# A change to a kernel

A Trainium2 kernel in raw Bass. Each change is traced through the code before it is run; then its result is given, and at the end why.

## The inputs

From the reference program:

~~~python
kernel_name = 'mk_prb_d1_jaxref_r4_b799e8'
~~~

The reference program's inputs, by name, type and shape:

~~~text
L0_attn_x: float32 [16, 1024, 256]
L0_attn_Wq: float32 [256, 256]
L0_attn_bq: float32 [256]
L0_attn_Wk: float32 [256, 256]
L0_attn_bk: float32 [256]
L0_attn_Wv: float32 [256, 256]
L0_attn_bv: float32 [256]
L0_attn_Wo: float32 [256, 256]
L0_attn_bo: float32 [256]
L0_attn_token_positions: int32 [512]
L0_ffn_W_fc: float32 [1024, 256]
L0_ffn_W_proj: float32 [256, 1024]
~~~

## The kernel

This version passes the check below. Parts that the changes do not touch are left out, as marked.

~~~python
from contextlib import ExitStack
import numpy as np
import concourse.bass as bass
from concourse import mybir
F32, F32R, BF16, I32 = mybir.dt.float32, mybir.dt.float32r, mybir.dt.bfloat16, mybir.dt.int32
ALU, ACT, AX = mybir.AluOpType, mybir.ActivationFunctionType, mybir.AxisListType
P = 128
B, S, D = 16, 1024, 256
H, DK, F = 16, 16, 1024
NF = DK // 2
THETA, LN_EPS, SCALE = 10000.0, 1e-5, 1.0 / DK ** 0.5
BETA, THRESHOLD, STEPS = 0.9, 1.0, 5
NT = S // P
G = 512
NG = S // G
KD = D // P
NFT = F // P
NTILE = H // 2
NQUAD = H // 4
VW = DK + 1
BOUND_HALF = 131 / 256
GAP_LIMIT = 64.0 / SCALE
MASKED = -1e30
UNITS = [(0, 0), (3, 0), (2, 0), (1, 0), (0, 1), (7, 1), (6, 1), (5, 1), (4, 1), (1, 1), (2, 1), (3, 1)]
assert sorted(UNITS) == [(kt, g) for kt in range(NT) for g in range(NG) if (g + 1) * G > kt * P]
NU = len(UNITS)
NUNIT = NQUAD * NU
GROUP_END = [n for n in range(NU) if n + 1 == NU or UNITS[n + 1][1] != UNITS[n][1]]
DIAG = [kt // (G // P) == g for kt, g in UNITS]
ND = sum(DIAG)
LAG = 2
NPB = 3
NSLOT = 2
def first_query(kt, g):
    return max(kt * P, g * G)
def width(n):
    kt, g = UNITS[n % NU]
    return (g + 1) * G - first_query(kt, g)
def diag_before(n):
    return n // NU * ND + sum(DIAG[:n % NU])
NFC = NG * NFT
FRONT = 4
MLP_END = NUNIT - 8
def mlp_halves():
    items = [item for i in range(FRONT, NFC) for item in ((0, i), (1, i - 1))] + [(1, NFC - 1)]
    halves = [(c, i, half) for c, i in items for half in range(2)]
    total, done, steps, taken = sum(width(n) for n in range(MLP_END)), 0, [], 0
    for n in range(NUNIT + LAG):
        done += width(n) if n < MLP_END else 0
        upto = len(halves) * done // total
        steps.append(halves[taken:upto])
        taken = upto
    return steps
def spike_thresholds():
    f = np.float32
    def count(y):
        mem, spikes = f(0), 0
        for _ in range(STEPS):
            reset = f(mem - f(THRESHOLD) > 0)
            mem = f(f(f(BETA) * mem + y) - reset * f(THRESHOLD))
            spikes += bool(mem - f(THRESHOLD) > 0)
        return spikes
    edges = []
    for n in range(1, STEPS + 1):
        lo, hi = f(0), f(2)
# ... lines 66 to 71 left out
def layer_kernel(nc, x, wqk, bqk, wv, bv, wfc, wproj, wo, bo, tables, consts, out):
    edges = spike_thresholds()
    with ExitStack() as ctx:
        KB = 1024
        arena_at = (nc.sbuf_base + 31) // 32 * 32
        ctx.enter_context(nc.sbuf_tensor("arena", [P, 28 * KB // 4], F32))
        def shared(name, shape, dt, at):
            return nc.alloc_sbuf_tensor_at(name, shape, dt, offset=arena_at + at)
        def sb(name, shape, dt=F32):
            return ctx.enter_context(nc.sbuf_tensor(name, shape, dt))
        probs = [shared(f"probs{i}", [P, 4, G], F32, 8 * KB * i) for i in range(NPB)]
        planes = [shared(f"planes{i}", [P, 2, 2, G], F32R, 8 * KB * i) for i in range(2)]
        rot = [shared(f"rot{i}", [P, 2, G], F32, (16 + 4 * i) * KB) for i in range(2)]
        rot_b = shared("rot_b", [P, 2, G], F32, 24 * KB)
        wqk_in = shared("wqk_in", [P, KD, 4 * P], F32, 0)
        wv_in = shared("wv_in", [P, KD, D], F32, 4 * KB)
        wfc_in = shared("wfc_in", [P, KD, F], F32, 8 * KB)
        wproj_in = shared("wproj_in", [P, NFT, D], F32, 16 * KB)
        xn_at = (nc.sbuf_base + 31) // 32 * 32
        xn = sb("xn", [P, NT, D])
        squares = nc.alloc_sbuf_tensor_at("squares", [P, 4, 2, G], BF16, offset=xn_at)
        h_sq, h_hi, h_lo = ([sb(f"{n}{i}", [P, G], dt) for i in range(2)]
                            for n, dt in (("h_sq", F32), ("h_hi", F32R), ("h_lo", F32R)))
        count = sb("count", [P, G])
        q_stack = sb("q_stack", [P, NTILE, S], F32R)
        k_stack = sb("k_stack", [P, NTILE, S], F32R)
        wqk_hi, wqk_lo = sb("wqk_hi", [P, KD, 4 * P], F32R), sb("wqk_lo", [P, KD, 4 * P], F32R)
# ... lines 99 to 105 left out
        resid = sb("resid", [P, NT, D])
        attn = sb("attn", [P, KD, S])
        numer_at = (nc.sbuf_base + 31) // 32 * 32
        numer = sb("numer", [P, S])
        shift = nc.alloc_sbuf_tensor_at("shift", [64, S], F32R, offset=numer_at)
        own_qk = nc.alloc_sbuf_tensor_at("own_qk", [P, NG, 2, G], BF16, offset=numer_at)
        denom = sb("denom", [64, P])
        recip_at = (nc.sbuf_base + 31) // 32 * 32
# ... lines 114 to 126 left out
        recip_dram = nc.dram_tensor("recip_dram", [KD, H // KD, S], F32, kind="Internal").ap()
        pair = [ctx.enter_context(nc.psum_tensor(f"pair{i}", [P, 2, G], F32)) for i in range(4)]
        pv_bank, fc_bank, proj_bank = pair[2][:, 0, :], pair[2][:, 1, :], pair[3]
        xT_bank = (pair[2][:, 1, :], pair[3][:, 0, :], pair[3][:, 1, :], pair[2][:, 1, :])
        v_bank = (pair[1][:, 0, :], pair[1][:, 1, :], pair[2][:, 0, :], pair[2][:, 1, :])
        QK_PAIR = (0, 1, 3, 0)
        def sem(name):
            return ctx.enter_context(nc.semaphore(name))
# ... lines 135 to 138 left out
        rstd_done, xn_done, xb_done = sem("rstd_done"), sem("xn_done"), sem("xb_done")
        xT_ps, xT_hi_done, xT_lo_done = sem("xT_ps"), sem("xT_hi_done"), sem("xT_lo_done")
        qk_ps, rot_done, rot_sum = sem("qk_ps"), sem("rot_done"), sem("rot_sum")
        plane_hi, plane_lo, sq_done = sem("plane_hi"), sem("plane_lo"), sem("sq_done")
        stacked = [sem("stacked0"), sem("stacked1")]
# ... lines 144 to 146 left out
        own_done, norm_ps, norm_used, gap_done, gap_max, flag_done = (
            sem(n) for n in ("own_done", "norm_ps", "norm_used", "gap_done", "gap_max", "flag_done"))
        max_ps, max_done, max_step = sem("max_ps"), sem("max_done"), sem("max_step")
        shift_done, shift_in = sem("shift_done"), sem("shift_in")
        fc_ps, relu_done, sq_h, h_hi_done, h_lo_done, proj_done = (
            sem(n) for n in ("fc_ps", "relu_done", "sq_h", "h_hi_done", "h_lo_done", "proj_done"))
        spike_step, resid_done = sem("spike_step"), sem("resid_done")
# ... lines 154 to 157 left out
        denom_in, recip_done = sem("denom_in"), sem("recip_done")
        recip_out, recip_in, attn_done = sem("recip_out"), sem("recip_in"), sem("attn_done")
        NMAX = H * NT
        STACK_DMAS = 2 * 3 * 2
        HALVES = mlp_halves()
        STEPS_ALL = range(NUNIT + LAG)
        CONTRACTED = {i: n for n in STEPS_ALL for c, i, half in HALVES[n] if c and half}
        XT_AT = {NUNIT - 2 + n: n for n in range(4)}
        assert max(CONTRACTED.values()) < NUNIT - 6 and LAG == 2
        SPIKES_AT = {CONTRACTED[g * NFT + NFT - 1] + a: (g, a) for g in range(NG) for a in range(2)}
        GROUP_ENDS = {q * NU + n + LAG: (q, g) for q in range(NQUAD) for g, n in enumerate(GROUP_END)}
        STATS_AT, ROOT_AT, XN_AT, BO_AT = 4, 14, 18, 6
        INVERT_AT, DIVIDE_AT = 2 * NU + LAG + 3, 2 * NU + LAG + 9
        stood = sem("stood")
        def alone(eng, s, value):
            eng.wait_ge(s, value)
            eng.sem_inc(stood, 1)
        block = ctx.enter_context(nc.Block())
        @block.sync
        def _(sp):
            for dst, src in ((wqk_in, wqk), (wv_in, wv), (wfc_in, wfc), (wproj_in, wproj)):
                sp.dma_start(dst[:, :, :], src.rearrange("(k p) n -> p k n", p=P)).then_inc(w_in, 16)
            sp.dma_start(const[:, :], consts).then_inc(consts_in, 16)
            sp.dma_start(wo_sb[:, :, :], wo.rearrange("(k p) n -> p k n", p=P)).then_inc(consts_in, 16)
# ... lines 182 to 185 left out
            def load_x(b, last):
                if last is not None:
                    alone(sp, norm_ps, last + 1)
                sp.dma_start(xn[:, :, :], x[b].rearrange("(t p) d -> p t d", p=P)).then_inc(x_in, 16)
            def load_resid(b):
                sp.dma_start(resid[:, :, :], x[b].rearrange("(t p) d -> p t d", p=P)).then_inc(resid_in, 16)
            def stack(b):
                for u in range(4):
                    g, is_k = u // 2, u % 2
                    dst = k_stack if is_k else q_stack
                    buf = planes[u % 2]
                    for lo in range(2):
                        sp.wait_ge(plane_lo if lo else plane_hi, b * 4 + u + 1)
                        for half in range(2):
                            for part in range(3):
                                if lo != (part == (1 if is_k else 2)):
                                    continue
                                for eo in range(2):
                                    row = 64 * half + 16 * part + 8 * eo
                                    sp.dma_start(dst[row:row + NF, :, g * G:(g + 1) * G].bitcast(F32),
                                                 buf[64 * half:64 * half + 64, lo, eo, :].bitcast(F32)
                                                 ).then_inc(stacked[u % 2], 16)
            def store(b):
                for n in range(4):
                    alone(sp, out_done, b * 4 + n + 1)
                    sp.dma_start(out[b].rearrange("(t p) d -> p t d", p=P)[:, 2 * n:2 * n + 2, :],
                                 out_sb[n % 2][:, :, :]).then_inc(out_sent[n % 2], 16)
            def stored(b):
                for s in out_sent:
                    alone(sp, s, (b + 1) * 2 * 16)
            def load_shift(b):
                sp.wait_ge(shift_done, b + 1)
                for half in range(2):
                    for lo in range(2):
                        row = 64 * half + 48 + lo
                        src = 32 * lo + 8 * half
                        sp.dma_start(q_stack[row:row + 1, :, :].bitcast(F32), shift[src:src + 8, :].bitcast(F32)
                                     ).then_inc(shift_in, 16)
            def gather(b):
                for quad in range(NQUAD):
                    k, base = quad // 2, quad % 2 * 64
                    sp.wait_ge(numer_done, (b * NQUAD + quad) * 2 + 2)
                    sp.dma_start(denom[base // 2:base // 2 + 32, :], numer[DK:P:32, :]).then_inc(denom_in, 16)
                    for i in range(4):
                        sp.dma_start(attn[base + DK * i:base + DK * (i + 1), k, :],
                                     numer[32 * i:32 * i + DK, :]).then_inc(numer_in[k], 16)
                    if quad % 2:
                        sp.wait_ge(recip_done, b * KD + k + 1)
                        sp.dma_start(recip_dram[k].rearrange("h (c q) -> (h c) q", q=P), denom[:, :]
                                     ).then_inc(recip_out, 16)
                        alone(sp, recip_out, (b * KD + k + 1) * 16)
                        sp.dma_start(recip_rows[:, :],
                                     recip_dram[k].unsqueeze(1).broadcast_to([H // KD, DK, S])
                                     ).then_inc(recip_in, 16)
# ... lines 240 to 255 left out
        def _(pool):
            def chained(ins):
                ins.then_inc(ln_step, 1)
# ... lines 259 to 262 left out
            LN_OPS = 5
# ... lines 264 to 277 left out
            def add_bo(b):
                pool.wait_ge(resid_in, b * 16 + 16)
                for t in range(NT):
                    ins = pool.tensor_tensor(resid[:, t, :], resid[:, t, :], bo_sb[:, :], ALU.add)
                ins.then_inc(xb_done, 1)
            def add_bv(b):
                for t in range(NT):
                    if t % 2 == 0:
                        pool.wait_ge(v_copied, b * 4 + t // 2 + 1)
                    heads = v_sb[:, t, :, 0:DK]
                    ins = pool.tensor_tensor(heads, heads, bv_sb[:, :].rearrange("p (h d) -> p h d", d=DK), ALU.add)
                ins.then_inc(v_done, 1)
            def rotary(b, last):
                for u in range(4):
                    pool.wait_ge(rot_done, b * 4 + u + 1)
                    pool.tensor_tensor(rot[u % 2][:, :, :], rot[u % 2][:, :, :], rot_b[:, :, :], ALU.add
                                       ).then_inc(rot_sum, 1)
                    if u % 2:
                        if u == 1 and last is not None:
                            pool.wait_ge(numer_in[1], (last + 1) * 2 * 4 * 16)
                            pool.wait_ge(denom_in, (last + 1) * NQUAD * 16)
                        pool.wait_ge(rot_sum, b * 4 + u + 1)
                        pool.tensor_tensor(own_qk[:, u // 2, :, :], rot[0][:, :, :], rot[1][:, :, :], ALU.mult
                                           ).then_inc(own_done, 1)
            def widest_gap(b):
                alone(pool, gap_done, b + 1)
                pool.partition_all_reduce(gap_all[:, :], gap[:, :], H, bass.bass_isa.ReduceOp.max
                                          ).then_inc(gap_max, 1)
            def h_low(b, i):
                if i >= 2:
                    pool.wait_ge(proj_done, b * NFC + i - 1)
                pool.wait_ge(h_hi_done, b * NFC + i + 1)
                pool.tensor_tensor(h_lo[i % 2][:, :], h_sq[i % 2][:, :], h_hi[i % 2][:, :].bitcast(F32),
                                   ALU.subtract).then_inc(h_lo_done, 1)
            def mask(b, n):
                alone(pool, exp_done, (b * NUNIT + n) * 2 + 2)
                view = probs[n % NPB][:, :, 0:P]
                pool.affine_select(view, view, [[0, 4], [1, P]], ALU.is_ge, 0.0, base=0,
                                   channel_multiplier=-1).then_inc(mask_done, 1)
            def projection(b, last):
                rotary(b, last)
                h_low(b, 0)
                add_bv(b)
                widest_gap(b)
                for i in range(1, FRONT):
                    h_low(b, i)
            def attention(b, more):
                for n in STEPS_ALL:
                    for c, i, half in HALVES[n]:
                        if not c and half:
                            h_low(b, i)
                    if n < NUNIT and DIAG[n % NU]:
                        mask(b, n)
                    if n == BO_AT:
                        add_bo(b)
                    if n == ROOT_AT and more:
                        root(b + 1)
# ... lines 335 to 342 left out
        def _(act):
            def high_xT(b, n):
                g, k = n // 2, n % 2
                act.wait_ge(xT_ps, b * 4 + n + 1)
                act.activation(xT_hi[:, k, g * G:(g + 1) * G], xT_bank[n], ACT.Copy).then_inc(xT_hi_done, 1)
            def high_qk(b, u):
                act.wait_ge(rot_sum, b * 4 + u + 1)
                if u >= 2:
                    act.wait_ge(stacked[u % 2], (b * 2 + 1) * STACK_DMAS * 16)
                act.activation(planes[u % 2][:, 0, :, :], rot[u % 2][:, :, :], ACT.Copy).then_inc(plane_hi, 1)
                act.activation(squares[:, u, :, :], rot[u % 2][:, :, :], ACT.Square).then_inc(sq_done, 1)
            def take_v(b, n):
                act.wait_ge(v_ps, b * 4 + n + 1)
                act.activation(v_sb[:, 2 * n:2 * n + 2, :, 0:DK], v_bank[n].rearrange(
                    "p (t h d) -> p t h d", t=2, d=DK), ACT.Copy).then_inc(v_copied, 1)
            def projection(b):
                for u in range(3):
                    high_qk(b, u)
                for n in range(4):
                    take_v(b, n)
                high_qk(b, 3)
            def attention(b, more):
                for n in STEPS_ALL:
                    if n < NUNIT:
                        w = width(n)
                        if n >= NPB:
                            act.wait_ge(pv_done, b * NUNIT + n - NPB + 1)
                        for pr in range(2):
                            m = 2 * n + pr
                            act.wait_ge(scores_ps, b * 2 * NUNIT + m + 1)
                            act.activation(probs[n % NPB][:, 2 * pr:2 * pr + 2, 0:w], pair[m % NSLOT][:, :, 0:w],
                                           ACT.Exp, scale=SCALE).then_inc(exp_done, 1)
                    if more and n in XT_AT:
                        high_xT(b + 1, XT_AT[n])
# ... lines 377 to 385 left out
        def _(dve):
# ... lines 387 to 400 left out
            def statistics(b, t):
                if t == 0:
                    dve.wait_ge(x_in, b * 16 + 16)
                dve.bn_stats(stats[:, t, :], xn[:, t, :]).then_inc(stats_done, 1)
# ... lines 405 to 417 left out
            def normalise(b, t):
                dve.wait_ge(rstd_done, b + 1)
                dve.tensor_scalar(xn[:, t, :], xn[:, t, :], mean[:, t:t + 1], rstd[:, t:t + 1],
                                  ALU.subtract, ALU.mult).then_inc(xn_done, 1)
            def low_xT(b, n):
                g, k = n // 2, n % 2
                cols = slice(g * G, (g + 1) * G)
                dve.wait_ge(xT_hi_done, b * 4 + n + 1)
                dve.tensor_tensor(xT_lo[:, k, cols], xT_bank[n], xT_hi[:, k, cols].bitcast(F32),
                                  ALU.subtract).then_inc(xT_lo_done, 1)
            def rotate(b, u):
                g, is_k = u // 2, u % 2
                cos, sin = (table[:, n, g * G:(g + 1) * G] for n in range(2))
                even, odd = (pair[QK_PAIR[u]][:, eo, :] for eo in range(2))
                e_bias, o_bias = (bqk_sb[:, 2 * is_k + eo:2 * is_k + eo + 1] for eo in range(2))
                neg_o_bias = neg_bqk[:, 2 * is_k + 1:2 * is_k + 2]
                dve.wait_ge(qk_ps, b * 4 + u + 1)
                if u >= 1:
                    dve.wait_ge(rot_sum, b * 4 + u)
                if u >= 2:
                    dve.wait_ge(sq_done, b * 4 + u - 1)
                    dve.wait_ge(own_done, b * NG + 1)
                    dve.wait_ge(plane_lo, b * 4 + u - 1)
                part = rot[u % 2]
                dve.scalar_tensor_tensor(part[:, 0, :], even, e_bias, cos, ALU.add, ALU.mult)
                dve.scalar_tensor_tensor(part[:, 1, :], even, e_bias, sin, ALU.add, ALU.mult)
                dve.scalar_tensor_tensor(rot_b[:, 0, :], odd, neg_o_bias, sin, ALU.subtract, ALU.mult, reverse0=True)
                dve.scalar_tensor_tensor(rot_b[:, 1, :], odd, o_bias, cos, ALU.add, ALU.mult).then_inc(rot_done, 1)
            def low_qk(b, u):
                dve.wait_ge(plane_hi, b * 4 + u + 1)
                dve.tensor_tensor(planes[u % 2][:, 1, :, :], rot[u % 2][:, :, :],
                                  planes[u % 2][:, 0, :, :].bitcast(F32), ALU.subtract).then_inc(plane_lo, 1)
            def invert(b, k):
                dve.wait_ge(denom_in, (b * NQUAD + 2 * k + 2) * 16)
                dve.reciprocal(denom[:, :], denom[:, :]).then_inc(recip_done, 1)
            def divide(b, k):
                dve.wait_ge(numer_in[k], (b + 1) * 2 * 4 * 16)
                dve.wait_ge(recip_in, (b * KD + k + 1) * 16)
                dve.tensor_tensor(attn[:, k, :], attn[:, k, :], recip_rows[:, :], ALU.mult).then_inc(attn_done, 1)
            def finish(b):
                for n in range(4):
                    if n >= 2:
                        dve.wait_ge(out_sent[n % 2], (b * 2 + 1) * 16)
                    dve.wait_ge(wo_ps, b * 4 + n + 1)
                    dve.tensor_tensor(out_sb[n % 2][:, :, :], pair[n // 2][:, n % 2, :].rearrange(
                        "p (t d) -> p t d", d=D), resid[:, 2 * n:2 * n + 2, :], ALU.add).then_inc(out_done, 1)
            def bound(b):
                dve.wait_ge(norm_ps, b + 1)
                dve.tensor_reduce(k_max[:, :], pair[3][64:64 + H, :, :], AX.XY, ALU.max).then_inc(norm_used, 1)
                dve.tensor_reduce(q_gap[:, :], pair[3][32:32 + H, :, :], AX.XY, ALU.max).then_inc(norm_used, 1)
                dve.wait_ge(norm_used, b * 3 + 2)
                dve.scalar_tensor_tensor(gap[:, :], k_max[:, :], BOUND_HALF, q_gap[:, :], ALU.mult, ALU.add
                                         ).then_inc(gap_done, 1)
                dve.tensor_scalar(shift[0:H, :].rearrange("h (g q) -> h g q", q=G), pair[3][0:H, :, :],
                                  k_max[:, 0:1], -BOUND_HALF, ALU.add, ALU.mult).then_inc(norm_used, 1)
            def raise_flag(b):
                dve.wait_ge(gap_max, b + 1)
                dve.tensor_scalar(flag[:, :], gap_all[0:1, :], GAP_LIMIT, None, ALU.is_gt).then_inc(flag_done, 1)
            def exact_shift(b):
                flat = pair[1][:, :, :].rearrange("p a q -> p (a q)")
                for m in range(NMAX):
                    h, qt = m // NT, m % NT
                    col = (h % 2) * 8 + h // 2
                    dve.wait_ge(max_ps, b * (NMAX + 1) + m + 1)
                    dve.tensor_tensor(flat[:, qt * P:(qt + 1) * P], flat[:, qt * P:(qt + 1) * P], causal, ALU.add
                                      ).then_inc(max_step, 1)
                    dve.wait_ge(max_step, b * (NMAX + 1) + m + 1)
                    dve.tensor_reduce(row_max[:, qt, col:col + 1], flat[:, 0:(qt + 1) * P], AX.X, ALU.max
                                      ).then_inc(max_done, 1)
                dve.wait_ge(max_ps, b * (NMAX + 1) + NMAX + 1)
                heads = pair[0][0:H, :, :].rearrange("p a q -> p (a q)")
                dve.tensor_scalar(shift[0:H, :], heads, -1.0, None, ALU.mult).then_inc(max_step, 1)
                dve.wait_ge(max_step, b * (NMAX + 1) + NMAX + 1)
                dve.scalar_tensor_tensor(shift[32:32 + H, :], heads, -1.0, shift[0:H, :].bitcast(F32),
                                         ALU.mult, ALU.subtract).then_inc(shift_done, 1)
            def settle_shift(b):
                dve.wait_ge(flag_done, b + 1)
                dve.memset(row_max[:, :, :], 0.0)
                loose = dve.value_load(flag[0:1, 0:1], min_val=0, max_val=1)
                with dve.If(loose > 0):
                    exact_shift(b)
                with dve.Else():
                    dve.sem_inc(max_done, NMAX)
                    dve.sem_inc(max_step, NMAX + 1)
                    dve.memset(shift[32:32 + H, :].bitcast(F32), 0.0).then_inc(shift_done, 1)
            def activate_h(b, i):
                if i >= 2:
                    dve.wait_ge(h_lo_done, b * NFC + i - 1)
                dve.wait_ge(fc_ps, b * NFC + i + 1)
                dve.tensor_scalar(h_sq[i % 2][:, :], fc_bank, 0.0, None, ALU.max).then_inc(relu_done, 1)
                dve.wait_ge(relu_done, b * NFC + i + 1)
                dve.tensor_tensor(h_sq[i % 2][:, :], h_sq[i % 2][:, :], h_sq[i % 2][:, :], ALU.mult).then_inc(sq_h, 1)
                if i >= 2:
                    dve.wait_ge(proj_done, b * NFC + i - 1)
                dve.wait_ge(sq_h, b * NFC + i + 1)
                dve.tensor_copy(h_hi[i % 2][:, :], h_sq[i % 2][:, :]).then_inc(h_hi_done, 1)
            def spikes(b, g, a):
                base = ((b * NG + g) * 2 + a) * STEPS
                y = proj_bank[:, a, :]
                dve.wait_ge(proj_done, b * NFC + (g + 1) * NFT)
                if g or a:
                    dve.wait_ge(resid_done, b * 4 + g * 2 + a)
                for s, edge in enumerate(edges):
                    if s == 0:
                        dve.tensor_scalar(count[:, :], y, edge, None, ALU.is_gt).then_inc(spike_step, 1)
                    else:
                        dve.wait_ge(spike_step, base + s)
                        dve.scalar_tensor_tensor(count[:, :], y, edge, count[:, :], ALU.is_gt, ALU.add
                                                 ).then_inc(spike_step, 1)
                dve.wait_ge(xb_done, b + 1)
                dve.wait_ge(spike_step, base + STEPS)
                tiles = slice(4 * g + 2 * a, 4 * g + 2 * a + 2)
                dve.scalar_tensor_tensor(resid[:, tiles, :], count[:, :].rearrange("p (t d) -> p t d", d=D),
                                         1.0 / STEPS, resid[:, tiles, :], ALU.mult, ALU.add).then_inc(resid_done, 1)
            def take_numer(b, quad, g):
                dve.wait_ge(pv_done, b * NUNIT + quad * NU + GROUP_END[g] + 1)
                if g == 0 and quad >= 1:
                    dve.wait_ge(numer_in[(quad - 1) // 2], (b * 2 + (quad - 1) % 2 + 1) * 4 * 16)
                    dve.wait_ge(denom_in, (b * NQUAD + quad) * 16)
                dve.tensor_copy(numer[:, g * G:(g + 1) * G], pv_bank).then_inc(numer_done, 1)
            def projection(b, last):
                rotate(b, 0)
                rotate(b, 1)
                low_qk(b, 0)
                if last is not None:
                    invert(last, 1)
                rotate(b, 2)
                low_qk(b, 1)
                rotate(b, 3)
                low_qk(b, 2)
                if last is not None:
                    divide(last, 1)
                low_qk(b, 3)
                activate_h(b, 0)
                bound(b)
                if last is not None:
                    finish(last)
                activate_h(b, 1)
                raise_flag(b)
                for i in range(2, FRONT):
                    activate_h(b, i)
                settle_shift(b)
            def attention(b, more):
                for n in STEPS_ALL:
                    for c, i, half in HALVES[n]:
                        if not c and half:
                            activate_h(b, i)
                    if n in GROUP_ENDS:
                        take_numer(b, *GROUP_ENDS[n])
                    if n in SPIKES_AT:
                        spikes(b, *SPIKES_AT[n])
                    if n == INVERT_AT:
                        invert(b, 0)
                    if n == DIVIDE_AT:
                        divide(b, 0)
                    if more:
                        if STATS_AT <= n < STATS_AT + NT:
                            statistics(b + 1, n - STATS_AT)
                        if n == STATS_AT + NT:
                            variance(b + 1)
                        if XN_AT <= n < XN_AT + NT:
                            normalise(b + 1, n - XN_AT)
                        if n in XT_AT:
                            low_xT(b + 1, XT_AT[n])
# ... lines 582 to 597 left out
        def _(pe):
            def split_product(bank, parts):
                for n, (lhsT, rhs) in enumerate(parts):
                    ins = pe.matmul(bank, lhsT, rhs, start=n == 0, stop=n == len(parts) - 1)
                return ins
            def transpose(b, n):
                g, k = n // 2, n % 2
                pe.wait_ge(xn_done, b * NT + 4 * g + 4)
                if n == 3:
                    pe.wait_ge(xT_lo_done, b * 4 + 1)
                for t in range(4):
                    ins = pe.transpose(xT_bank[n][:, t * P:(t + 1) * P], xn[:, 4 * g + t, k * P:(k + 1) * P], ident)
                ins.then_inc(xT_ps, 1)
            def queries_keys(b):
                for u in range(4):
                    g, is_k = u // 2, u % 2
                    cols = slice(g * G, (g + 1) * G)
                    pe.wait_ge(xT_lo_done, b * 4 + (2 if u < 2 else 4))
                    if u == 3:
                        pe.wait_ge(rot_done, b * 4 + 1)
                    for eo in range(2):
                        m = slice((2 * is_k + eo) * P, (2 * is_k + eo + 1) * P)
                        parts = [p for k in range(KD) for p in (
                            (wqk_hi[:, k, m], xT_hi[:, k, cols]), (wqk_lo[:, k, m], xT_hi[:, k, cols]),
                            (wqk_hi[:, k, m], xT_lo[:, k, cols]))]
                        ins = split_product(pair[QK_PAIR[u]][:, eo, :], parts)
                    ins.then_inc(qk_ps, 1)
            def values(b, last):
                for t in range(NT):
                    n = t // 2
                    cols = slice(t * P, (t + 1) * P)
                    if t == 0:
                        pe.wait_ge(rot_done, b * 4 + 2)
                    if t == 4 and last is not None:
                        pe.wait_ge(numer_done, (last + 1) * NQUAD * 2)
                    parts = [p for k in range(KD) for p in (
                        (xT_hi[:, k, cols], wv_hi[:, k, :]), (xT_hi[:, k, cols], wv_lo[:, k, :]),
                        (xT_lo[:, k, cols], wv_hi[:, k, :]))]
                    ins = split_product(v_bank[n][:, (t % 2) * D:(t % 2 + 1) * D], parts)
                    if t % 2:
                        ins.then_inc(v_ps, 1)
            def output(b, next_b):
                pe.wait_ge(attn_done, b * KD + KD)
                for t in range(NT):
                    n = t // 2
                    if next_b is not None and t == 0:
                        pe.wait_ge(rot_done, next_b * 4 + 4)
                    if next_b is not None and t == 4:
                        pe.wait_ge(v_copied, next_b * 4 + 2)
                    ins = split_product(pair[n // 2][:, n % 2, (t % 2) * D:(t % 2 + 1) * D],
                                        [(attn[:, k, t * P:(t + 1) * P], wo_sb[:, k, :]) for k in range(KD)])
                    if t % 2:
                        ins.then_inc(wo_ps, 1)
            def norms(b):
                pe.wait_ge(sq_done, b * 4 + 4)
                pe.wait_ge(own_done, b * NG + NG)
                for g in range(NG):
                    q2, k2, own = (lambda eo: squares[:, 2 * g, eo, :], lambda eo: squares[:, 2 * g + 1, eo, :],
                                   lambda eo: own_qk[:, g, eo, :])
                    both = range(2)
                    split_product(pair[3][0:H, g, :], [(sel[:, 0, :], q2(eo)) for eo in both])
                    split_product(pair[3][64:64 + H, g, :], [(sel[:, 0, :], k2(eo)) for eo in both])
                    ins = split_product(pair[3][32:32 + H, g, :], [(sel[:, 1, :], q2(eo)) for eo in both]
                                        + [(sel[:, 2, :], own(eo)) for eo in both])
                ins.then_inc(norm_ps, 1)
            def row_maxima(b, last):
                flat = pair[1][:, :, :].rearrange("p a q -> p (a q)")
                for m in range(NMAX):
                    h, qt = m // NT, m % NT
                    rows = slice(64 * (h % 2), 64 * (h % 2) + 48)
                    if m == 0:
                        if last is not None:
                            pe.wait_ge(out_done, last * 4 + 4)
                        for s in stacked:
                            pe.wait_ge(s, (b + 1) * 2 * STACK_DMAS * 16)
                    else:
                        pe.wait_ge(max_done, b * NMAX + m)
                    for g in range(qt * P // G + 1):
                        w = min(G, (qt + 1) * P - g * G)
                        ins = pe.matmul(flat[:, g * G:g * G + w], q_stack[rows, h // 2, qt * P:(qt + 1) * P],
                                        k_stack[rows, h // 2, g * G:g * G + w], start=True, stop=True)
                    ins.then_inc(max_ps, 1)
                pe.wait_ge(max_done, (b + 1) * NMAX)
                for qt in range(NT):
                    ins = pe.transpose(pair[0][0:H, qt // 4, (qt % 4) * P:(qt % 4 + 1) * P], row_max[:, qt, :], ident)
# ... lines 683 to 697 left out
            def contract(b, i, half):
# ... lines 699 to 712 left out
                if half:
                    ins.then_inc(proj_done, 1)
            def whole(step, b, i):
                for half in range(2):
                    step(b, i, half)
            def projection(b, last):
                queries_keys(b)
                values(b, last)
                whole(expand, b, 0)
                norms(b)
                if last is not None:
                    output(last, b)
                for i in range(1, FRONT):
                    whole(expand, b, i)
                    whole(contract, b, i - 1)
                alone(pe, flag_done, b + 1)
                loose = pe.value_load(flag[0:1, 0:1], min_val=0, max_val=1)
                with pe.If(loose > 0):
                    row_maxima(b, last)
                with pe.Else():
                    pe.sem_inc(max_ps, NMAX + 1)
            def scores(b, n, last):
                quad, (kt, g) = n // NU, UNITS[n % NU]
                q0 = first_query(kt, g)
                for pr in range(2):
                    m = 2 * n + pr
                    if m >= NSLOT:
                        pe.wait_ge(exp_done, b * 2 * NUNIT + m - NSLOT + 1)
                    elif last is not None:
                        pe.wait_ge(out_done, last * 4 + 2 * m + 2)
                    for half in range(2):
                        rows = slice(64 * half, 64 * half + 64)
                        tile = 2 * quad + pr
                        ins = pe.matmul(pair[m % NSLOT][:, half, 0:width(n)],
                                        k_stack[rows, tile, kt * P:(kt + 1) * P], q_stack[rows, tile, q0:(g + 1) * G],
                                        start=True, stop=True)
                    ins.then_inc(scores_ps, 1)
# ... lines 750 to 764 left out
            def attention(b, last, more):
                for s in stacked:
                    pe.wait_ge(s, (b + 1) * 2 * STACK_DMAS * 16)
                pe.wait_ge(shift_in, (b + 1) * 4 * 16)
                for n in STEPS_ALL:
                    if n < NUNIT:
                        scores(b, n, last)
                    for c, i, half in HALVES[n]:
                        (contract if c else expand)(b, i, half)
                    if more and n in XT_AT:
                        if n == min(XT_AT):
                            pe.wait_ge(resid_done, b * 4 + 4)
                        transpose(b + 1, XT_AT[n])
                    if n >= LAG:
                        weigh(b, n - LAG)
# ... lines 780 to 790 left out
def rotary_tables():
    inv_freq = (np.float32(1.0) / np.float32(THETA) ** (np.arange(0, DK, 2, dtype=np.float32) / np.float32(DK))).astype(np.float32)
    angles = np.arange(S, dtype=np.float32)[None, :] * inv_freq[:, None]
    rows = np.tile(np.repeat(np.arange(NF), NTILE), 2)
    return np.stack([np.cos(angles), np.sin(angles)]).astype(np.float32)[:, rows, :]
def fixed_masks():
    i = np.arange(P)
    ident = (i[:, None] == i[None, :]).astype(np.float32)
    causal = np.where(i[None, :] <= i[:, None], 0.0, MASKED).astype(np.float32)
    head = i // 64 * NTILE + i % NTILE
    mine = (head[:, None] == np.arange(H)[None, :]).astype(np.float32)
    return np.concatenate([ident, causal, mine, np.float32(BOUND_HALF) * mine, -mine], axis=1)
def kernel(**inputs):
# ... lines 804 to 806 left out
    half, freq, tile = (v.ravel() for v in np.meshgrid(np.arange(2), np.arange(NF), np.arange(NTILE), indexing="ij"))
    column = (2 * tile + half) * DK + 2 * freq
    order = [column, column + 1]
# ... lines 810 to 824 left out
    for name, v in laid.items():
        v = np.ascontiguousarray(v)
        arrays[f"in_{name}"] = v
        args.append(nc.dram_tensor(f"in_{name}", v.shape, mybir.dt.from_np(v.dtype), kind="ExternalInput").ap())
    args.append(nc.dram_tensor("out", (B, S, D), F32, kind="ExternalOutput").ap())
# ... lines 830 to 833 left out
~~~

## The check

Each version is built for the chip and then run in the instruction-level simulator with its race detector on. The run must end, and the outputs must be finite and agree with the reference within bounds. A version can fail by a data race, a semaphore race, a deadlock, NaN or inf, wrong values, a read of memory that it has not written, or a refusal by the build. The simulator fills memory that was never written with NaN and refuses most reads of bytes that still belong to an earlier tile.

## Change 1, to the kernel above

~~~diff
--- before.py
+++ after.py
@@ -40,7 +40,7 @@
     return n // NU * ND + sum(DIAG[:n % NU])
 NFC = NG * NFT
 FRONT = 4
-MLP_END = NUNIT - 8
+MLP_END = NUNIT - 9
 def mlp_halves():
     items = [item for i in range(FRONT, NFC) for item in ((0, i), (1, i - 1))] + [(1, NFC - 1)]
     halves = [(c, i, half) for c, i in items for half in range(2)]
@@ -74,7 +74,7 @@
     with ExitStack() as ctx:
         KB = 1024
         arena_at = (nc.sbuf_base + 31) // 32 * 32
-        ctx.enter_context(nc.sbuf_tensor("arena", [P, 28 * KB // 4], F32))
+        ctx.enter_context(nc.sbuf_tensor("arena", [P, 32 * KB // 4], F32))
         def shared(name, shape, dt, at):
             return nc.alloc_sbuf_tensor_at(name, shape, dt, offset=arena_at + at)
         def sb(name, shape, dt=F32):
@@ -82,7 +82,7 @@
         probs = [shared(f"probs{i}", [P, 4, G], F32, 8 * KB * i) for i in range(NPB)]
         planes = [shared(f"planes{i}", [P, 2, 2, G], F32R, 8 * KB * i) for i in range(2)]
         rot = [shared(f"rot{i}", [P, 2, G], F32, (16 + 4 * i) * KB) for i in range(2)]
-        rot_b = shared("rot_b", [P, 2, G], F32, 24 * KB)
+        rot_b = [shared(f"rot_b{i}", [P, 2, G], F32, (24 + 4 * i) * KB) for i in range(2)]
         wqk_in = shared("wqk_in", [P, KD, 4 * P], F32, 0)
         wv_in = shared("wv_in", [P, KD, D], F32, 4 * KB)
         wfc_in = shared("wfc_in", [P, KD, F], F32, 8 * KB)
@@ -90,9 +90,9 @@
         xn_at = (nc.sbuf_base + 31) // 32 * 32
         xn = sb("xn", [P, NT, D])
         squares = nc.alloc_sbuf_tensor_at("squares", [P, 4, 2, G], BF16, offset=xn_at)
-        h_sq, h_hi, h_lo = ([sb(f"{n}{i}", [P, G], dt) for i in range(2)]
-                            for n, dt in (("h_sq", F32), ("h_hi", F32R), ("h_lo", F32R)))
-        count = sb("count", [P, G])
+        h_sq = sb("h_sq", [P, G])
+        h_hi, h_lo = ([sb(f"{n}{i}", [P, G], F32R) for i in range(2)] for n in ("h_hi", "h_lo"))
+        count = sb("count", [P, G], BF16)
         q_stack = sb("q_stack", [P, NTILE, S], F32R)
         k_stack = sb("k_stack", [P, NTILE, S], F32R)
         wqk_hi, wqk_lo = sb("wqk_hi", [P, KD, 4 * P], F32R), sb("wqk_lo", [P, KD, 4 * P], F32R)
@@ -107,7 +107,7 @@
         attn = sb("attn", [P, KD, S])
         numer_at = (nc.sbuf_base + 31) // 32 * 32
         numer = sb("numer", [P, S])
-        shift = nc.alloc_sbuf_tensor_at("shift", [64, S], F32R, offset=numer_at)
+        shift = nc.alloc_sbuf_tensor_at("shift", [H, S], F32R, offset=numer_at)
         own_qk = nc.alloc_sbuf_tensor_at("own_qk", [P, NG, 2, G], BF16, offset=numer_at)
         denom = sb("denom", [64, P])
         recip_at = (nc.sbuf_base + 31) // 32 * 32
@@ -158,13 +158,14 @@
         denom_in, recip_done = sem("denom_in"), sem("recip_done")
         recip_out, recip_in, attn_done = sem("recip_out"), sem("recip_in"), sem("attn_done")
         NMAX = H * NT
-        STACK_DMAS = 2 * 3 * 2
+        STACK_DMAS = 3 * 2
         HALVES = mlp_halves()
         STEPS_ALL = range(NUNIT + LAG)
         CONTRACTED = {i: n for n in STEPS_ALL for c, i, half in HALVES[n] if c and half}
         XT_AT = {NUNIT - 2 + n: n for n in range(4)}
         assert max(CONTRACTED.values()) < NUNIT - 6 and LAG == 2
-        SPIKES_AT = {CONTRACTED[g * NFT + NFT - 1] + a: (g, a) for g in range(NG) for a in range(2)}
+        SPIKES_AT = {CONTRACTED[g * NFT + NFT - 1] + 2 * a + part: (g, a, range(3 * part, 3 * part + 3))
+                     for g in range(NG) for a in range(2) for part in range(2)}
         GROUP_ENDS = {q * NU + n + LAG: (q, g) for q in range(NQUAD) for g, n in enumerate(GROUP_END)}
         STATS_AT, ROOT_AT, XN_AT, BO_AT = 4, 14, 18, 6
         INVERT_AT, DIVIDE_AT = 2 * NU + LAG + 3, 2 * NU + LAG + 9
@@ -196,15 +197,12 @@
                     buf = planes[u % 2]
                     for lo in range(2):
                         sp.wait_ge(plane_lo if lo else plane_hi, b * 4 + u + 1)
-                        for half in range(2):
-                            for part in range(3):
-                                if lo != (part == (1 if is_k else 2)):
-                                    continue
-                                for eo in range(2):
-                                    row = 64 * half + 16 * part + 8 * eo
-                                    sp.dma_start(dst[row:row + NF, :, g * G:(g + 1) * G].bitcast(F32),
-                                                 buf[64 * half:64 * half + 64, lo, eo, :].bitcast(F32)
-                                                 ).then_inc(stacked[u % 2], 16)
+                        for part in range(3):
+                            if lo != (part == (1 if is_k else 2)):
+                                continue
+                            for eo in range(2):
+                                sp.dma_start(dst[2 * part + eo:P:NF, :, g * G:(g + 1) * G].bitcast(F32),
+                                             buf[:, lo, eo, :].bitcast(F32)).then_inc(stacked[u % 2], 16)
             def store(b):
                 for n in range(4):
                     alone(sp, out_done, b * 4 + n + 1)
@@ -214,13 +212,13 @@
                 for s in out_sent:
                     alone(sp, s, (b + 1) * 2 * 16)
             def load_shift(b):
-                sp.wait_ge(shift_done, b + 1)
-                for half in range(2):
-                    for lo in range(2):
-                        row = 64 * half + 48 + lo
-                        src = 32 * lo + 8 * half
-                        sp.dma_start(q_stack[row:row + 1, :, :].bitcast(F32), shift[src:src + 8, :].bitcast(F32)
-                                     ).then_inc(shift_in, 16)
+                for n in range(2):
+                    if n == 0:
+                        sp.wait_ge(norm_used, b * 3 + 3)
+                    else:
+                        alone(sp, shift_in, b * 2 * 16 + 16)
+                        sp.wait_ge(shift_done, b + 1)
+                    sp.dma_start(q_stack[6:P:64, :, :].bitcast(F32), shift[:, :].bitcast(F32)).then_inc(shift_in, 16)
             def gather(b):
                 for quad in range(NQUAD):
                     k, base = quad // 2, quad % 2 * 64
@@ -290,7 +288,7 @@
             def rotary(b, last):
                 for u in range(4):
                     pool.wait_ge(rot_done, b * 4 + u + 1)
-                    pool.tensor_tensor(rot[u % 2][:, :, :], rot[u % 2][:, :, :], rot_b[:, :, :], ALU.add
+                    pool.tensor_tensor(rot[u % 2][:, :, :], rot[u % 2][:, :, :], rot_b[u % 2][:, :, :], ALU.add
                                        ).then_inc(rot_sum, 1)
                     if u % 2:
                         if u == 1 and last is not None:
@@ -307,7 +305,7 @@
                 if i >= 2:
                     pool.wait_ge(proj_done, b * NFC + i - 1)
                 pool.wait_ge(h_hi_done, b * NFC + i + 1)
-                pool.tensor_tensor(h_lo[i % 2][:, :], h_sq[i % 2][:, :], h_hi[i % 2][:, :].bitcast(F32),
+                pool.tensor_tensor(h_lo[i % 2][:, :], h_sq[:, :], h_hi[i % 2][:, :].bitcast(F32),
                                    ALU.subtract).then_inc(h_lo_done, 1)
             def mask(b, n):
                 alone(pool, exp_done, (b * NUNIT + n) * 2 + 2)
@@ -317,10 +315,10 @@
             def projection(b, last):
                 rotary(b, last)
                 h_low(b, 0)
-                add_bv(b)
                 widest_gap(b)
                 for i in range(1, FRONT):
                     h_low(b, i)
+                add_bv(b)
             def attention(b, more):
                 for n in STEPS_ALL:
                     for c, i, half in HALVES[n]:
@@ -356,10 +354,13 @@
                 act.activation(v_sb[:, 2 * n:2 * n + 2, :, 0:DK], v_bank[n].rearrange(
                     "p (t h d) -> p t h d", t=2, d=DK), ACT.Copy).then_inc(v_copied, 1)
             def projection(b):
-                for u in range(3):
-                    high_qk(b, u)
-                for n in range(4):
-                    take_v(b, n)
+                high_qk(b, 0)
+                high_qk(b, 1)
+                take_v(b, 0)
+                take_v(b, 1)
+                high_qk(b, 2)
+                take_v(b, 2)
+                take_v(b, 3)
                 high_qk(b, 3)
             def attention(b, more):
                 for n in STEPS_ALL:
@@ -432,17 +433,16 @@
                 e_bias, o_bias = (bqk_sb[:, 2 * is_k + eo:2 * is_k + eo + 1] for eo in range(2))
                 neg_o_bias = neg_bqk[:, 2 * is_k + 1:2 * is_k + 2]
                 dve.wait_ge(qk_ps, b * 4 + u + 1)
-                if u >= 1:
-                    dve.wait_ge(rot_sum, b * 4 + u)
                 if u >= 2:
+                    dve.wait_ge(rot_sum, b * 4 + u - 1)
                     dve.wait_ge(sq_done, b * 4 + u - 1)
                     dve.wait_ge(own_done, b * NG + 1)
                     dve.wait_ge(plane_lo, b * 4 + u - 1)
                 part = rot[u % 2]
                 dve.scalar_tensor_tensor(part[:, 0, :], even, e_bias, cos, ALU.add, ALU.mult)
                 dve.scalar_tensor_tensor(part[:, 1, :], even, e_bias, sin, ALU.add, ALU.mult)
-                dve.scalar_tensor_tensor(rot_b[:, 0, :], odd, neg_o_bias, sin, ALU.subtract, ALU.mult, reverse0=True)
-                dve.scalar_tensor_tensor(rot_b[:, 1, :], odd, o_bias, cos, ALU.add, ALU.mult).then_inc(rot_done, 1)
+                dve.scalar_tensor_tensor(rot_b[u % 2][:, 0, :], odd, neg_o_bias, sin, ALU.subtract, ALU.mult, reverse0=True)
+                dve.scalar_tensor_tensor(rot_b[u % 2][:, 1, :], odd, o_bias, cos, ALU.add, ALU.mult).then_inc(rot_done, 1)
             def low_qk(b, u):
                 dve.wait_ge(plane_hi, b * 4 + u + 1)
                 dve.tensor_tensor(planes[u % 2][:, 1, :, :], rot[u % 2][:, :, :],
@@ -481,15 +481,12 @@
                     dve.wait_ge(max_ps, b * (NMAX + 1) + m + 1)
                     dve.tensor_tensor(flat[:, qt * P:(qt + 1) * P], flat[:, qt * P:(qt + 1) * P], causal, ALU.add
                                       ).then_inc(max_step, 1)
-                    dve.wait_ge(max_step, b * (NMAX + 1) + m + 1)
+                    dve.wait_ge(max_step, b * NMAX + m + 1)
                     dve.tensor_reduce(row_max[:, qt, col:col + 1], flat[:, 0:(qt + 1) * P], AX.X, ALU.max
                                       ).then_inc(max_done, 1)
                 dve.wait_ge(max_ps, b * (NMAX + 1) + NMAX + 1)
                 heads = pair[0][0:H, :, :].rearrange("p a q -> p (a q)")
-                dve.tensor_scalar(shift[0:H, :], heads, -1.0, None, ALU.mult).then_inc(max_step, 1)
-                dve.wait_ge(max_step, b * (NMAX + 1) + NMAX + 1)
-                dve.scalar_tensor_tensor(shift[32:32 + H, :], heads, -1.0, shift[0:H, :].bitcast(F32),
-                                         ALU.mult, ALU.subtract).then_inc(shift_done, 1)
+                dve.tensor_tensor(shift[:, :], shift[:, :].bitcast(F32), heads, ALU.subtract).then_inc(shift_done, 1)
             def settle_shift(b):
                 dve.wait_ge(flag_done, b + 1)
                 dve.memset(row_max[:, :, :], 0.0)
@@ -498,37 +495,39 @@
                     exact_shift(b)
                 with dve.Else():
                     dve.sem_inc(max_done, NMAX)
-                    dve.sem_inc(max_step, NMAX + 1)
-                    dve.memset(shift[32:32 + H, :].bitcast(F32), 0.0).then_inc(shift_done, 1)
+                    dve.sem_inc(max_step, NMAX)
+                    dve.sem_inc(shift_done, 1)
             def activate_h(b, i):
-                if i >= 2:
-                    dve.wait_ge(h_lo_done, b * NFC + i - 1)
+                if i >= 1:
+                    dve.wait_ge(h_lo_done, b * NFC + i)
                 dve.wait_ge(fc_ps, b * NFC + i + 1)
-                dve.tensor_scalar(h_sq[i % 2][:, :], fc_bank, 0.0, None, ALU.max).then_inc(relu_done, 1)
+                dve.tensor_scalar(h_sq[:, :], fc_bank, 0.0, None, ALU.max).then_inc(relu_done, 1)
                 dve.wait_ge(relu_done, b * NFC + i + 1)
-                dve.tensor_tensor(h_sq[i % 2][:, :], h_sq[i % 2][:, :], h_sq[i % 2][:, :], ALU.mult).then_inc(sq_h, 1)
+                dve.tensor_tensor(h_sq[:, :], h_sq[:, :], h_sq[:, :], ALU.mult).then_inc(sq_h, 1)
                 if i >= 2:
                     dve.wait_ge(proj_done, b * NFC + i - 1)
                 dve.wait_ge(sq_h, b * NFC + i + 1)
-                dve.tensor_copy(h_hi[i % 2][:, :], h_sq[i % 2][:, :]).then_inc(h_hi_done, 1)
-            def spikes(b, g, a):
+                dve.tensor_copy(h_hi[i % 2][:, :], h_sq[:, :]).then_inc(h_hi_done, 1)
+            def spikes(b, g, a, stages):
                 base = ((b * NG + g) * 2 + a) * STEPS
                 y = proj_bank[:, a, :]
-                dve.wait_ge(proj_done, b * NFC + (g + 1) * NFT)
-                if g or a:
-                    dve.wait_ge(resid_done, b * 4 + g * 2 + a)
-                for s, edge in enumerate(edges):
+                for s in stages:
                     if s == 0:
-                        dve.tensor_scalar(count[:, :], y, edge, None, ALU.is_gt).then_inc(spike_step, 1)
+                        dve.wait_ge(proj_done, b * NFC + (g + 1) * NFT)
+                        if g or a:
+                            dve.wait_ge(resid_done, b * 4 + g * 2 + a)
+                        dve.tensor_scalar(count[:, :], y, edges[s], None, ALU.is_gt).then_inc(spike_step, 1)
+                    elif s < STEPS:
+                        dve.wait_ge(spike_step, base + s)
+                        dve.scalar_tensor_tensor(count[:, :], y, edges[s], count[:, :], ALU.is_gt, ALU.add
+                                                 ).then_inc(spike_step, 1)
                     else:
-                        dve.wait_ge(spike_step, base + s)
-                        dve.scalar_tensor_tensor(count[:, :], y, edge, count[:, :], ALU.is_gt, ALU.add
-                                                 ).then_inc(spike_step, 1)
-                dve.wait_ge(xb_done, b + 1)
-                dve.wait_ge(spike_step, base + STEPS)
-                tiles = slice(4 * g + 2 * a, 4 * g + 2 * a + 2)
-                dve.scalar_tensor_tensor(resid[:, tiles, :], count[:, :].rearrange("p (t d) -> p t d", d=D),
-                                         1.0 / STEPS, resid[:, tiles, :], ALU.mult, ALU.add).then_inc(resid_done, 1)
+                        dve.wait_ge(xb_done, b + 1)
+                        dve.wait_ge(spike_step, base + STEPS)
+                        tiles = slice(4 * g + 2 * a, 4 * g + 2 * a + 2)
+                        dve.scalar_tensor_tensor(
+                            resid[:, tiles, :], count[:, :].rearrange("p (t d) -> p t d", d=D), 1.0 / STEPS,
+                            resid[:, tiles, :], ALU.mult, ALU.add).then_inc(resid_done, 1)
             def take_numer(b, quad, g):
                 dve.wait_ge(pv_done, b * NUNIT + quad * NU + GROUP_END[g] + 1)
                 if g == 0 and quad >= 1:
@@ -547,11 +546,11 @@
                 low_qk(b, 2)
                 if last is not None:
                     divide(last, 1)
+                activate_h(b, 0)
                 low_qk(b, 3)
-                activate_h(b, 0)
-                bound(b)
                 if last is not None:
                     finish(last)
+                bound(b)
                 activate_h(b, 1)
                 raise_flag(b)
                 for i in range(2, FRONT):
@@ -664,8 +663,9 @@
                 flat = pair[1][:, :, :].rearrange("p a q -> p (a q)")
                 for m in range(NMAX):
                     h, qt = m // NT, m % NT
-                    rows = slice(64 * (h % 2), 64 * (h % 2) + 48)
+                    rows = slice(64 * (h % 2), 64 * (h % 2) + 64)
                     if m == 0:
+                        pe.wait_ge(shift_in, b * 2 * 16 + 16)
                         if last is not None:
                             pe.wait_ge(out_done, last * 4 + 4)
                         for s in stacked:
@@ -719,9 +719,9 @@
                 queries_keys(b)
                 values(b, last)
                 whole(expand, b, 0)
-                norms(b)
                 if last is not None:
                     output(last, b)
+                norms(b)
                 for i in range(1, FRONT):
                     whole(expand, b, i)
                     whole(contract, b, i - 1)
@@ -765,7 +765,7 @@
             def attention(b, last, more):
                 for s in stacked:
                     pe.wait_ge(s, (b + 1) * 2 * STACK_DMAS * 16)
-                pe.wait_ge(shift_in, (b + 1) * 4 * 16)
+                pe.wait_ge(shift_in, (b + 1) * 2 * 16)
                 for n in STEPS_ALL:
                     if n < NUNIT:
                         scores(b, n, last)
~~~

### Trace

1. Hunks in order.
 - `MLP_END` 40 to 39.
 - Arena 28 to 32 KB; `rot_b` becomes two buffers at 24 and 28 KB.
 - `h_sq` becomes one buffer; `count` becomes BF16.
 - `shift` becomes [16, S].
 - `STACK_DMAS` 12 to 6; `SPIKES_AT` carries stage ranges.
 - `stack` writes stepped rows; `load_shift` issues two DMAs to rows 6 and 70.
 - `rotary`, `h_low` and `rotate` use the new buffers; Pool's `add_bv` moves last; ACT interleaves `take_v`.
 - `exact_shift` and `settle_shift` use one shift row; `max_step` counts NMAX.
 - `activate_h` waits are tightened; `spikes` is staged.
 - DVE and PE projection orders change; `row_maxima` reads 64 rows and waits on `shift_in`; the final `shift_in` wait becomes 32 per batch.

2. Space. The arena adds 4 KB, `h_sq` gives back 2 KB and `count` 1 KB, so the net is +1 KB per partition. The other tensors are partly left out, so no total can be formed. `wproj_in` ends at 16+8 = 24 KB and `probs2` ends at 24 KB, so `rot_b` overlaps neither.

3. Does `rotate(1)` race now that its `rot_sum` wait is gone? It writes `rot[1]` and `rot_b[1]`, while Pool's u=0 add touches `rot[0]` and `rot_b[0]`. For u=2, `rot_sum >= b*4+1` covers Pool's u=0 read of `rot_b[0]`; for u=3, `b*4+2` covers u=1. Across batches, `low_qk(3)` waits `plane_hi` b*4+4, which follows `rot_sum` b*4+4. The own product of u=3 is covered by `own_done` in `norms`, ahead of the next `qk_ps` on PE. Ordered.

4. `stack` layout. P=128 and NF=8, so `dst[2*part+eo:P:NF]` has 16 rows, shape [16, 8, 512], against a source of [128, 512]. Source partition 64*half+8*freq+tile lands in row 64*half+8*freq+2*part+eo, tile `tile`. Q and K use the same map, and each (part, eo) gets slots 0..5 of every eight rows. Each u issues 3*2 = 6 DMAs; two u's share a semaphore, giving 192 per batch. ACT's `(b*2+1)*6*16` is 96 at b=0, and PE waits for 192. The counts agree. A partition step in dim 0 of a DMA already appears as `numer[DK:P:32, :]`, and it stays in dim 0, where the Trainium skill's DMA page says the partition is taken from.

5. Who fills slots 6 and 7 of each eight rows? Scores read all 64 rows. Previously rows 50..63 of each half had to be preset, with K ones at 48 and 49. The presetting lines are left out. A whole-tensor preset (q zero, k one) serves both layouts; one limited to the upper rows would not. The printed lines do not decide this, so it stays a residual risk, not a finding.

6. Shift. Source [16, S] against destination [2, 8, S] puts head half*8+tile at row 6+64*half, matching `head` in `fixed_masks`. `bound` writes `shift` after `norm_ps`, which follows PE's reads of `own_qk` in the same bytes. The third `norm_used` gives b*3+3, which the first DMA awaits. In the loose branch, PE waits `shift_in` b*32+16, so maxima are of s+shift0, and shift0 − max(s+shift0) = −max s: correct. The DVE overwrite follows `max_ps`, hence follows the first DMA. The second DMA waits both `shift_in` and `shift_done`. In the Else branch `shift` is unchanged and `sem_inc(shift_done, 1)` guards no new write. Dropping the low row rounds a shift common to all keys of a query, which cancels in numerator and denominator.

7. Semaphore values. `max_step` gets 128 per batch in either branch and waits reach b*128+128. `shift_in` gets 32, and attention waits (b+1)*32. The 16 wait can be met only by the first DMA, since the second is issued after it completes.

8. Single `h_sq`. `activate_h(1)` waits `h_lo_done` 1, so Pool's `h_low(0)` has read `h_sq`; it in turn waited for the `h_hi` copy. For i=15 the wait is 15. At the next batch i=0 has no wait. `spikes` waited for `proj_done` 16; contract's own wait on `h_lo_done` is left out, but its data use of `h_lo` requires it. DVE's relu, square and copy are chained by `relu_done` and `sq_h`.

9. Does Pool's new order cycle with DVE? Pool: rotary, h_low(0), widest_gap, h_low(1..3), add_bv. DVE: activate_h(0), low_qk(3), finish, bound, activate_h(1), raise_flag, activate_h(2). `widest_gap` needs `bound`, which precedes `activate_h(1)`; `activate_h(2)` needs `h_low(1)`, after `widest_gap`. No cycle.

10. Does `activate_h(0)` before `low_qk(3)` block? It needs `fc_ps`, then `v_copied` 4, then ACT `take_v(3)`, which sits behind `high_qk(2)`. That needs `stacked[0]` from u=0, fed by `low_qk(0)`. `take_v(0..1)` needs `rot_done` 2 only. `finish` needs `output(last)`, which needs `divide(last,1)`, earlier on DVE, and `rot_done` 4 and `v_copied` 2. All are available. `load_shift` after `finish` was already required by the old `shift_done` wait, so an SP order with `store` first is implied.

11. Staged spikes. In units of 128 columns one quad's widths are 4,1,2,3,4,1,2,3,4,4,4,4 = 36, and 39 steps give 115. With 50 halves, C7's second half (index 19) needs done ≥ 46, at n=15. Spikes run at 15, 16, 17 and 18. C8's first half (index 22) needs done 51 (22) then 53 (23), so it is at n=18. If PE waits there for `resid_done` 2, must DVE first pass something PE has yet to issue? DVE step 17 needs expand 9 and weigh(15), both within PE step 17; DVE step 18 has no activate_h or take_numer before spikes. No deadlock. C15 ends at n=38, so spikes run 38..41, before PE's wait at 46. The assert 38 < 42 holds.

12. Stages 0..2 and 3..5 cover five edges plus the update; `spike_step` totals 5 per (g, a). `count` holds 0..5, exact in BF16, and a1 waits `resid_done` before reusing it. All its SBUF and PSUM operands are ordinary for DVE.

13. PSUM. `norms` writes `pair[3]` after `sq_done` 4 and `own_done` 2, so `rotate(2)` has finished there. `output` uses pairs 0 and 1, guarded by `rot_done` 4 and `v_copied` 2. `row_maxima` keeps `out_done`.

14. No fault follows from the printed lines. The riskiest new access is the in-place rewrite of `shift` beside the first DMA, closed by `pe.wait_ge(shift_in, b * 2 * 16 + 16)`. The main doubt is the unseen preset of slots 6 and 7. The forecast is a pass.

Verdict before the run: it passes the check (chance of passing: 84 in 100).

### Result

The version passed the check.

## Why change 1 passed

A near version failed with a data race:

~~~text
RaceCondition: Single-core race (core 0)
WRITE(q_stack) without proper synchronization with prior op WRITE(q_stack) that updates shift_in to 16, but this WRITE only waited on shift_in >= 0. Both are SDMA packets (numbered per (queue, engine) ring, over the whole run, in the order their producers registered them): prior is packets on HWDGE queue of SP (qSPDynamicHW) engines 0,1 (#36 on engine 0); current is packets on HWDGE queue of SP (qSPDynamicHW) engines 0,1 (#37 on engine 0): same ring (engine 0), but no packet from #36 up to (not including) #37 carries DMB or WB, and a bit on the later packet itself orders nothing before it. Rem [cut]
[cut]
~~~

From that version to this one:

~~~diff
--- before.py
+++ after.py
@@ -217,4 +217,5 @@
                         sp.wait_ge(norm_used, b * 3 + 3)
                     else:
+                        alone(sp, shift_in, b * 2 * 16 + 16)
                         sp.wait_ge(shift_done, b + 1)
                     sp.dma_start(q_stack[6:P:64, :, :].bitcast(F32), shift[:, :].bitcast(F32)).then_inc(shift_in, 16)
~~~

The easiest place to break is `load_shift`. Change 1 sends both shift DMAs into the same `q_stack[6:P:64, :, :]`, where the old code gave each of its four DMAs its own row.

The wait on `shift_done` alone does not order them. In the `dve.Else()` branch `dve.sem_inc(shift_done, 1)` comes with no wait on the first DMA. The loose branch does get there through PE's `shift_in` wait and `max_ps`.

The line that holds is `alone(sp, shift_in, b * 2 * 16 + 16)`. The first DMA of batch b brings `shift_in` to 32b+16, and the second is issued only after that. PE's `pe.wait_ge(shift_in, b * 2 * 16 + 16)` can then count only the first DMA, and `(b + 1) * 2 * 16` counts both.

The near version lacks exactly this line. Its message names a WRITE of `q_stack` that "only waited on shift_in >= 0" after one that "updates shift_in to 16", on the same SP ring.

The deciding rule stands in the message and in the Trainium skill's DMA page: DMAs through the same engine and queue are not ordered, so the full completion count must be awaited first. A run on a chip is not run.

The trace in hindsight. The forecast was right. Steps 6 and 7 decided it: "The second DMA waits both `shift_in` and `shift_done`", and the 16 wait is met by the first DMA alone. Step 14 ranked the rewrite of `shift` as riskiest; the near run shows that the exposed pair is the two writes of `q_stack`, which step 7 had closed without calling it a write pair. Step 5 left the preset of slots 6 and 7 open, and the pass settles that for the simulator. Steps 8 and 10 leaned on unseen lines of `contract` and `expand` and on the unseen SP order. The recounts of step 11 hold: 36, 115, n=15, n=18, n=38.

To carry over. When a change makes two DMAs write the same bytes in turn, check on every branch that the second is issued only after the full completion count of the first, whatever queue they share.
